# A change to a kernel

A Trainium2 kernel in raw Bass. Each change is traced through the code before it is run; then its result is given, and at the end why.

## The inputs

From the reference program:

~~~python
kernel_name = 'mk_macaron_d1_jaxref_r8_30e8dd'
_drawn_inputs = setup_inputs
def setup_inputs(seed: int=0):
    np.random.seed(seed)
    _w = jnp.asarray
    def _L0_attn_setup():
        import jax, jax.numpy as jnp
        import numpy as np
        B, T, D = (4, 256, 128)
        NUM_HEADS, HEAD_DIM = (16, 64)
        ROPE_THETA = 10000.0
        def precompute_freqs_cis(dim, max_seq_len, theta=10000.0):
            inv_freq = 1.0 / theta ** (jnp.arange(0, dim, 2, dtype=jnp.float32) / dim)
            freqs = jnp.outer(jnp.arange(max_seq_len, dtype=jnp.float32), inv_freq)
            return (jnp.cos(freqs), jnp.sin(freqs))
        def apply_rotary_emb(x, cos, sin):
            c = cos[None, None, :, :]
            s = sin[None, None, :, :]
            x1, x2 = jnp.split(x.astype(jnp.float32), 2, axis=-1)
            return jnp.concatenate([x1 * c - x2 * s, x1 * s + x2 * c], axis=-1).astype(x.dtype)
        key = jax.random.key(seed)
        ks = jax.random.split(key, 5)
        scale = 1.0 / np.sqrt(D)
        return {'x': jax.random.normal(ks[0], (B, T, D), dtype=jnp.float32), 'wq': jax.random.normal(ks[1], (NUM_HEADS * HEAD_DIM, D), dtype=jnp.float32) * scale, 'wk': jax.random.normal(ks[2], (NUM_HEADS * HEAD_DIM, D), dtype=jnp.float32) * scale, 'wv': jax.random.normal(ks[3], (NUM_HEADS * HEAD_DIM, D), dtype=jnp.float32) * scale, 'wo': jax.random.normal(ks[4], (D, NUM_HEADS * HEAD_DIM), dtype=jnp.float32) * scale}
    _L0_attn_in = _L0_attn_setup()
    def _L0_ffn_setup():
        import jax, jax.numpy as jnp
        import numpy as np
        DIM = 128
        HIDDEN = 384
        SCALE = 1.0 / 127.0
        def _dequant(w_int, dtype):
            return w_int.astype(dtype) * jnp.asarray(SCALE, dtype)
        key = jax.random.key(seed)
        k_x, k_g, k_u, k_d = jax.random.split(key, 4)
        x = jax.random.normal(k_x, (4, 256, DIM), dtype=jnp.float32)
        w_gate = jax.random.randint(k_g, (HIDDEN, DIM), -127, 128, dtype=jnp.int32)
        w_up = jax.random.randint(k_u, (HIDDEN, DIM), -127, 128, dtype=jnp.int32)
        w_down = jax.random.randint(k_d, (DIM, HIDDEN), -127, 128, dtype=jnp.int32)
        return {'x': x, 'w_gate': w_gate, 'w_up': w_up, 'w_down': w_down}
    _L0_ffn_in = _L0_ffn_setup()
    _d = {'L0_attn_x': _L0_attn_in['x'], 'L0_attn_wq': _L0_attn_in['wq'], 'L0_attn_wk': _L0_attn_in['wk'], 'L0_attn_wv': _L0_attn_in['wv'], 'L0_attn_wo': _L0_attn_in['wo'], 'L0_ffn_w_gate': _L0_ffn_in['w_gate'], 'L0_ffn_w_up': _L0_ffn_in['w_up'], 'L0_ffn_w_down': _L0_ffn_in['w_down']}
    _x0 = _d['L0_attn_x']
    _d['L0_attn_x'] = jax.random.normal(jax.random.fold_in(jax.random.key(seed), 1), (4, 1024, 128), dtype=_x0.dtype)
    del _x0
    return _d
def setup_inputs(seed=0):
    import zlib
    import numpy as np
    out = dict(_drawn_inputs(seed))
    spreads = {}
    factors = {'L0_attn_wq': 8.0, 'L0_attn_wk': 8.0, 'L0_attn_wv': 8.0, 'L0_attn_wo': 8.0}
    for name, (base, spread) in spreads.items():
        noise = np.random.default_rng([zlib.crc32(name.encode()), seed]).standard_normal(out[name].shape)
        drawn = base * np.exp(spread * noise) if base else spread * noise
        out[name] = jnp.asarray(drawn.astype(out[name].dtype))
    for name, factor in factors.items():
        out[name] = (out[name] * factor).astype(out[name].dtype)
    return out
~~~

## The kernel

This version passes the check below. Parts that the changes do not touch are left out, as marked.

~~~python
import concourse.bass as bass
from concourse import mybir
from collections import namedtuple
from contextlib import ExitStack
F32 = mybir.dt.float32
F32R = mybir.dt.float32r
BF16 = mybir.dt.bfloat16
INT32 = mybir.dt.int32
ACT = mybir.ActivationFunctionType
ALU = mybir.AluOpType
AX = mybir.AxisListType
BATCH, SEQ, DIM = 4, 1024, 128
HEADS, HEAD_DIM, HIDDEN = 16, 64, 384
# ... lines 14 to 18 left out
P = 128
CHUNK = 512
N_CHUNKS = TOKENS // CHUNK
FF_TILES = HIDDEN // P
PAIRS = HEADS // 2
ALL_PAIRS = BATCH * PAIRS
BLOCKS = SEQ // P
HALF = HEAD_DIM // 2
# ... lines 27 to 29 left out
def some(count):
    return not isinstance(count, int) or count > 0
def settle(engine):
    engine.nop(nofuse=True)
# ... lines 34 to 38 left out
def macaron_half(nc, tag, x, x_arrived, x_rest_arrived, weights, mean_of, eps_col, mem_a, mem_b, banks, xn_out,
                 x_out, stored, ahead):
    (gate_high, gate_low), (up_high, up_low), w_down = weights
    with ExitStack() as ctx:
        def sem(name):
            return ctx.enter_context(nc.semaphore(f"{tag}_{name}"))
        def sb(name, shape, dt=F32):
            return ctx.enter_context(nc.sbuf_tensor(f"{tag}_{name}", shape, dt))
# ... lines 47 to 56 left out
        high_done, low_done = sem("high_done"), sem("low_done")
# ... lines 58 to 70 left out
        def cols(c):
# ... lines 72 to 80 left out
        with nc.Block() as block:
# ... lines 82 to 295 left out
            def _(sp):
                def body(i):
                    for u in range(2):
                        c = 2 * i + u
                        if norm_b:
                            sp.wait_ge(xn_b_low_done, c + 1)
                            sp.dma_start(xn_out[:, :, cols(c)], xn_b_parts[u][:].bitcast(F32)).then_inc(stored[u], 16)
                        else:
                            sp.wait_ge(x_done, c + 1)
                            sp.dma_start(x_out[:, cols(c)], x[:, cols(c)]).then_inc(stored[u], 16)
                if norm_b:
                    for n in range(PAIRS // 2):
                        sp.wait_ge(w_low_done, n + 1)
                        for pair in (2 * n, 2 * n + 1):
                            sp.dma_start(ahead.w_out[pair], w_parts[:, pair, :, :].bitcast(F32)).then_inc(w_stored, 16)
                body(0)
                if norm_b:
                    sp.wait_ge(w_stored, 16 * PAIRS)
                    for u in range(2):
                        sp.wait_ge(stored[u], 16)
                    sp.dma_start(ahead.w_qk[:].bitcast(F32), ahead.w_out[0][:, :, 0:256]).then_inc(ahead.qk_loaded, 16)
                    sp.dma_start(ahead.w_v[:].bitcast(F32), ahead.w_out[0][:, :, 256:512]).then_inc(ahead.v_loaded, 16)
                    sp.dma_start(ahead.xn_cur[:].bitcast(F32), xn_out[:, :, 0:SEQ]).then_inc(ahead.xn_loaded, 16)
# ... lines 319 to 323 left out
def attention(nc, x, xn_dram, xn_stored, wo_pairs, ahead_of, cos, sin, tables_arrived, constants,
              probs_mem, v_stage, banks):
    ones64, tri_mask, ident, ident16, mask16 = constants
# ... lines 327 to 329 left out
    with ctx:
        def sb(name, shape, dt=F32):
            return ctx.enter_context(nc.sbuf_tensor(name, shape, dt))
# ... lines 333 to 354 stand in the diff
        probs = probs_mem[:].rearrange("p (s h c) -> p s h c", s=4, h=2)
# ... lines 356 to 369 stand in the diff
        scores_full, probs_done = sem("scores_full"), sem("probs_done")
        out_step, sum_step = sem("out_step"), sem("sum_step")
        norm_full, norm_free = sem("norm_full"), sem("norm_free")
        ln_sum_done, inv_done, head_done = sem("ln_sum_done"), sem("inv_done"), sem("head_done")
        STEPS = [(0, j) for j in (0, 1, 3, 2)] + [(1, j) for j in (0, 1, 7, 2, 6, 3, 5, 4)]
        LAST = [3, 11]
# ... lines 376 to 388 stand in the diff
        def proj_unit(p2, u, n):
            return 12 * p2 + 8 * u + n + 1
        def v_unit(quad, n):
            return 12 * quad + 4 + n + 1
        def sums_through(p, s):
# ... lines 394 to 409 stand in the diff
                        pe.wait_ge(xn_loaded, 16 * (p2 + 1))
                freed = proj_unit(p2, u, 0 if ahead else n) - 1
                if some(freed):
                    pe.wait_ge(proj_free, freed)
                out = (ahead_banks[n] if ahead else proj_bank)[:]
                w, xs = slice(t * P, (t + 1) * P), slice(c * CHUNK, (c + 1) * CHUNK)
                nc.tensor.matmul(out, w_qk[:, 0, w], xn_cur[:, 0, xs], start=True, stop=False)
                nc.tensor.matmul(out, w_qk[:, 0, w], xn_cur[:, 1, xs], start=False, stop=False)
                nc.tensor.matmul(out, w_qk[:, 1, w], xn_cur[:, 0, xs], start=False, stop=True).then_inc(proj_full, 1)
# ... lines 419 to 445 stand in the diff
                if some(2 * NS * p + 2 * s + h - 1):
                    pe.wait_ge(probs_done, 2 * NS * p + 2 * s + h - 1)
                nc.tensor.matmul(scores[h][:, x0:], k_hh[u][h][:, j * P:(j + 1) * P], q_hl[u][h][:, q], start=True, stop=False)
                if s in DIAG:
                    nc.tensor.matmul(scores[h][:, x0:x0 + P], ident16[:], mask16[:], start=False, stop=False)
                nc.tensor.matmul(scores[h][:, x0:], k_l1[u][h][:, j * P:(j + 1) * P], q_hm[u][h][:, q], start=False,
                                 stop=True).then_inc(scores_full, 1)
            def times_v(p, u, s):
                c, j = STEPS[s]
                x0 = first_col(s)
                if j == 0:
                    if some(2 * (p - 1) + c + 1):
                        pe.wait_ge(head_done, 2 * (p - 1) + c + 1)
                pe.wait_ge(probs_done, 2 * NS * p + 2 * s + 2)
                for h in range(2):
                    last = nc.tensor.matmul(out_bank[c][HEAD_DIM * h:HEAD_DIM * (h + 1), x0:],
                                            v_cur[:, u, j, HEAD_DIM * h:HEAD_DIM * (h + 1)], probs[:, s % SLOTS, h, x0:],
                                            start=(j == 0), stop=(s == LAST[c]))
                last.then_inc(out_step, 1)
            def sum_probs(p, c):
                pe.wait_ge(sum_step, sums_through(p, LAST[c]))
# ... lines 467 to 473 stand in the diff
                if c == 0:
                    pe.wait_ge(wo_loaded[u], 16 * (i + 1))
                pe.wait_ge(head_done, 2 * p + c + 1)
                pe.wait_ge(norm_free, 4 * p + 2 * c + 1)
                nc.tensor.matmul(norm_bank[:], wo_cur[:, u, :], head_out[:, c, :], start=True, stop=True).then_inc(norm_full, 1)
            def pair(i, u, first, last):
                p = 2 * i + u
                has_prev, has_next, has_next2 = not (first and u == 0), not (last and u == 1), not last
                for s in range(NS):
# ... lines 483 to 494 stand in the diff
                        times_v(p - 1, 1 - u, s - LAG + NS)
                    if s == 2 and has_prev:
                        sum_probs(p - 1, 1)
# ... lines 498 to 525 stand in the diff
                for u in range(2):
# ... lines 527 to 531 left out
            sum_probs(ALL_PAIRS - 1, 1)
# ... lines 533 to 557 stand in the diff
                    if some(copied0):
                        act.wait_ge(v_copied[0], copied0)
                    if some(copied1):
                        act.wait_ge(v_copied[1], copied1)
                nc.scalar.activation(v_stage[:, 2 * n:2 * n + 2, :], proj_bank[:].rearrange("p (b d) -> p b d", b=2),
                                     ACT.Copy).then_inc(proj_free, 1)
# ... lines 564 to 573 left out
            def invert(p, c):
                act.wait_ge(norm_full, 4 * p + 2 * c + 1)
                if some(2 * p + c):
                    act.wait_ge(inv_done, 2 * p + c)
                nc.scalar.activation(ln_sum[:], norm_bank[:], ACT.Ln).then_inc(norm_free, 1)
                act.wait_ge(norm_free, 4 * p + 2 * c + 1)
                if some(2 * (p - 1) + c + 1):
                    act.wait_ge(head_done, 2 * (p - 1) + c + 1)
                nc.scalar.activation(inv_sum[:, c, :], ln_sum[:], ACT.Exp, scale=-1.0).then_inc(inv_done, 1)
            def pair(i, u, first, last):
                p = 2 * i + u
                has_prev, has_next2 = not (first and u == 0), not last
# ... lines 586 to 610 stand in the diff
                for u in range(2):
# ... lines 612 to 614 left out
            invert(ALL_PAIRS - 1, 1)
# ... lines 616 to 662 stand in the diff
                dve.wait_ge(out_step, NS * p + LAST[c] + 1)
                if some(4 * (p - 1) + 2 * c + 2):
                    dve.wait_ge(norm_full, 4 * (p - 1) + 2 * c + 2)
                nc.vector.tensor_tensor(head_out[:, c, :], out_bank[c][:], inv_sum[:, c, :], ALU.mult).then_inc(head_done, 1)
            def add_to_x(p, batch, c):
                dve.wait_ge(norm_full, 4 * p + 2 * c + 2)
                cols = bass.ds(batch * SEQ + c * CHUNK, CHUNK)
                nc.vector.tensor_tensor(x[:, cols], norm_bank[:], x[:, cols], ALU.add).then_inc(norm_free, 1)
            def pair(i, u, first, last):
# ... lines 672 to 709 stand in the diff
                for u in range(2):
# ... lines 711 to 713 left out
            normalise(ALL_PAIRS - 1, 1)
# ... lines 715 to 726 stand in the diff
                if (c, j) == (1, 0):
                    return
                pool.wait_ge(probs_done, 2 * NS * p + 2 * s + 2)
                if j == 0 or (c, j) == (1, 1):
                    if some(4 * (p - 1) + 2 * c + 1):
# ... lines 732 to 734 left out
                if (c, j) == (0, 0):
# ... lines 736 to 742 stand in the diff
                        last = nc.gpsimd.tensor_tensor(acc[:, x0:], probs[:, (s - 1) % SLOTS, h, x0:], new, ALU.add)
                    else:
                        last = nc.gpsimd.tensor_tensor(acc[:, x0:], acc[:, x0:], new, ALU.add)
                last.then_inc(sum_step, 1)
# ... lines 747 to 762 stand in the diff
                for u in range(2):
# ... lines 764 to 767 left out
        def _(sp):
            def load_qk(w_index):
                sp.dma_start(w_qk[:].bitcast(F32), w_split[w_index][:, :, 0:256]).then_inc(qk_loaded, 16)
            def load_v_and_xn(w_index, batch):
                sp.dma_start(w_v[:].bitcast(F32), w_split[w_index][:, :, 256:512]).then_inc(v_loaded, 16)
# ... lines 773 to 805 stand in the diff
                    load_wo(1 - u, (2 * i + u + 1) % PAIRS)
# ... lines 807 to 826 stand in the diff
                for u in range(2):
# ... lines 828 to 832 left out
def macaron(nc, x_t, w_gate_t, w_up_t, w_down_t, w_qkv, wo_pairs, cos_d, sin_d, y_t):
    xn_dram = nc.dram_tensor("xn_scratch", [P, 2, TOKENS], F32, kind="Internal").ap()
    w_split = nc.dram_tensor("w_scratch", [PAIRS, P, 2, 512], F32, kind="Internal").ap()
    ctx = ExitStack()
    with ctx:
        def sb(name, shape, dt=F32):
            return ctx.enter_context(nc.sbuf_tensor(name, shape, dt))
# ... lines 840 to 842 left out
        cos, sin = sb("cos", [P, SEQ]), sb("sin", [P, SEQ])
        split_weights = [[sb(f"w_{n}_{part}", [P, HIDDEN], F32R) for part in ("high", "low")] for n in ("gate", "up")]
        w_down = sb("w_down", [P, FF_TILES, DIM])
        mean_of, eps_col = sb("mean_of", [P, P]), sb("eps_col", [P, 1])
        ones64, tri_mask, ident = sb("ones64", [P, HEAD_DIM]), sb("tri_mask", [P, CHUNK]), sb("ident", [P, P])
# ... lines 848 to 852 left out
        def sem(name):
            return ctx.enter_context(nc.semaphore(name))
        x_arrived, x_rest_arrived, tables_arrived = sem("x_arrived"), sem("x_rest_arrived"), sem("tables_arrived")
        w_arrived, qk_loaded, v_loaded, xn_loaded = (sem(n) for n in ("w_arrived", "qk_loaded", "v_loaded", "xn_loaded"))
        first_half = ctx.enter_context(ExitStack())
        w_plain = first_half.enter_context(nc.sbuf_tensor("w_plain", [P, PAIRS, 512], F32))
        ahead = Ahead(w_plain, w_arrived, w_split, w_qk, w_v, xn_cur, qk_loaded, v_loaded, xn_loaded)
        xn_stored, x_stored = ([sem(f"{n}_stored{u}") for u in range(2)] for n in ("xn", "x"))
        with ExitStack() as setup:
# ... lines 862 to 864 left out
            constants = setup.enter_context(nc.semaphore("constants"))
            dequantised, high_done, low_done = (setup.enter_context(nc.semaphore(n)) for n in (
                "dequantised", "w_high_done", "w_low_done"))
            with nc.Block() as block:
# ... lines 869 to 881 left out
                def _(dve):
# ... lines 883 to 889 left out
                    for n in range(2):
# ... lines 891 to 893 left out
                        high, low = split_weights[n]
# ... lines 895 to 898 left out
                    nc.vector.tensor_scalar(w_down[:].rearrange("p k d -> p (k d)"), w_int[2][:], DEQUANT, None,
                                            ALU.mult).then_inc(dequantised, 1)
# ... lines 901 to 921 left out
        attention(nc, x, xn_dram, xn_stored, wo_pairs, ahead, cos, sin, tables_arrived,
                  (ones64, tri_mask, ident, ident16, mask16), shared_a, v_stage, banks)
        macaron_half(nc, "second", x, None, None, weights, mean_of, eps_col, mem_a, mem_b, banks, None, y_t,
                     x_stored, None)
def kernel(L0_attn_x, L0_attn_wq, L0_attn_wk, L0_attn_wv, L0_attn_wo, L0_ffn_w_gate, L0_ffn_w_up, L0_ffn_w_down):
    import numpy as np
    import concourse.bacc as bacc
# ... lines 929 to 935 stand in the diff
    angles = np.outer(inv_freq, np.arange(SEQ, dtype=np.float32)).astype(np.float32)
    c, s = np.cos(angles).astype(np.float32), np.sin(angles).astype(np.float32)
    arrays = {
        "x_t": np.ascontiguousarray(np.asarray(L0_attn_x).reshape(TOKENS, DIM).T),
# ... lines 940 to 951 stand in the diff
    r = run_bass_kernel_spmd(nc, [arrays], core_ids=[0])
    return np.asarray(r.results[0]["y_t"]).T.reshape(BATCH, SEQ, DIM)
~~~

## The check

Each version is built for the chip and then run in the instruction-level simulator with its race detector on. The run must end, and the outputs must be finite and agree with the reference within bounds. A version can fail by a data race, a semaphore race, a deadlock, NaN or inf, wrong values, a read of memory that it has not written, or a refusal by the build. The simulator fills memory that was never written with NaN and refuses most reads of bytes that still belong to an earlier tile.

## Change 1, to the kernel above

~~~diff
--- before.py
+++ after.py
@@ -333,22 +333,19 @@
         def sem(name):
             return ctx.enter_context(nc.semaphore(name))
         wo_cur = sb("wo_cur", [P, 2, DIM])
-        high = [[sb(f"high_{t}{u}", [P, SEQ], F32R) for t in "qk"] for u in range(2)]
-        low = [[sb(f"low_{t}{u}", [P, SEQ], F32R) for t in "qk"] for u in range(2)]
+        parts = [sb(f"parts{u}", [P, 2, 2, SEQ], F32R) for u in range(2)]
         k_hh = [[sb(f"k_hh{u}{h}", [P, SEQ], F32R) for h in range(2)] for u in range(2)]
         q_hl = [[sb(f"q_hl{u}{h}", [P, SEQ], F32R) for h in range(2)] for u in range(2)]
         k_l1 = [[sb(f"k_l1{u}{h}", [HEAD_DIM + 1, SEQ], F32R) for h in range(2)] for u in range(2)]
         q_hm = [[sb(f"q_hm{u}{h}", [HEAD_DIM + 1, SEQ], F32R) for h in range(2)] for u in range(2)]
         v_cur = sb("v_cur", [P, 2, BLOCKS, P])
-        swapped = sb("swapped", [P, CHUNK])
-        t_cos = sb("t_cos", [P, CHUNK])
-        t_sin = sb("t_sin", [P, CHUNK])
-        rotated = sb("rotated", [P, CHUNK])
+        terms = sb("terms", [P, 4, CHUNK])
+        rotated = sb("rotated", [P, 2, CHUNK])
         max_scratch = sb("max_scratch", [P, CHUNK])
-        max_left = sb("max_left", [P, 2 * BLOCKS])
-        max_all = sb("max_all", [P, 2 * BLOCKS])
-        neg_max_rows = sb("neg_max_rows", [2 * BLOCKS, P], F32R)
-        psum_p = [[sb(f"psum_p{c}{h}", [P, CHUNK]) for h in range(2)] for c in range(2)]
+        max_left = sb("max_left", [P, BLOCKS])
+        max_all = [sb(f"max_all{c}", [P, P]) for c in range(2)]
+        neg_max_rows = [sb(f"neg_max_rows{c}", [BLOCKS, P], F32R) for c in range(2)]
+        psum_p = sb("psum_p", [P, 2, 2, CHUNK])
         ln_sum = sb("ln_sum", [P, CHUNK])
         inv_sum = sb("inv_sum", [P, 2, CHUNK])
         head_out = sb("head_out", [P, 2, CHUNK])
@@ -356,14 +353,16 @@
         scores, out_bank = banks[0:2], banks[2:4]
         max_bank, proj_bank, norm_bank = banks[4:6], banks[6], banks[7]
         ahead_banks = banks[0:4]
-        swapped_of, rotated_of = (swapped, inv_sum[:, 0, :]), (rotated, inv_sum[:, 1, :])
-        t_cos_of, t_sin_of = (t_cos, head_out[:, 0, :]), (t_sin, head_out[:, 1, :])
-        ones_done = sem("ones_done")
+        terms_of = (terms[:], psum_p[:].rearrange("p c h n -> p (c h) n"))
+        rotated_of = (rotated[:], head_out[:])
+        ones_done, zeros_done = sem("ones_done"), sem("zeros_done")
         wo_loaded = [sem(f"wo_loaded{u}") for u in range(2)]
-        filled = [sem(f"filled{u}") for u in range(2)]
+        filled_qk = [[sem(f"filled_qk{u}{c}") for c in range(2)] for u in range(2)]
+        filled_low = [sem(f"filled_low{u}") for u in range(2)]
+        max_sent = [[sem(f"max_sent{u}{c}") for c in range(2)] for u in range(2)]
         v_copied = [sem(f"v_copied{u}") for u in range(2)]
         proj_full, proj_free = sem("proj_full"), sem("proj_free")
-        swap_done, rope_done, add_done = sem("swap_done"), sem("rope_done"), sem("add_done")
+        rope_done, add_done = sem("rope_done"), sem("add_done")
         high_done, split_done = sem("high_done"), sem("split_done")
         max_full, max_free = sem("max_full"), sem("max_free")
         max_ready = sem("max_ready")
@@ -376,13 +375,17 @@
         NS = len(STEPS)
         DIAG = [s for s, (c, j) in enumerate(STEPS) if j >= 4 * c]
         SUMS = [s for s, (c, j) in enumerate(STEPS) if (c, j) != (1, 0)]
-        MAX_TILES = [(h, i, c) for h in range(2) for i in range(BLOCKS) for c in range(i // 4 + 1)]
-        NT = len(MAX_TILES) + 1
-        TILES_OF_STEP = [2, 4, 2, 4, 2, 4, 2, 4, 0, 0, 0, 0]
-        FIRST_TILE = [sum(TILES_OF_STEP[:s]) for s in range(len(STEPS))]
         LAG = 2
         SLOTS = 4
-        N_FILL = 16 * 14
+        MAX_UNITS = ([(0, h, i, 0) for h in range(2) for i in range(4)] + [(0, None, None, None)] +
+                     [(1, h, i, k) for h in range(2) for i in range(4, 8) for k in range(2)] + [(1, None, None, None)])
+        NT = len(MAX_UNITS)
+        ROWS_UNIT = [8, NT - 1]
+        MAX_AHEAD = {4: (0, 1), 5: (2, 3), 6: (5, 6), 7: (8, 9), 8: (11, 12), 9: (15, 16), 10: (18, 19), 11: (22, 23)}
+        MAX_BEHIND = {5: (4,), 6: (7,), 7: (10,), 8: (13, 14), 9: (17,), 10: (20, 21), 11: (24,)}
+        N_QK, N_LOW, N_SENT = 16 * 8, 16 * 4, 16 * 2
+        PROJ_AT = {0: 0, 1: 1, 2: 2, 3: 3}
+        V_AT = {(0, 5): 0, (0, 7): 1, (0, 9): 2, (0, 11): 3}
         def first_col(s):
             c, j = STEPS[s]
             return max(0, P * (j - 4 * c))
@@ -394,16 +397,11 @@
             return len(SUMS) * p + len([t for t in SUMS if t <= s])
         def sums_before(p, s, back):
             return sums_through(p, s - back) if s >= back else sums_through(p - 1, s - back + NS)
-        PROJ_AT = {1: 0, 3: 1, 5: 2, 7: 3}
-        ROPE_AT = {s + 1: n for s, n in PROJ_AT.items()}
-        HIGH_AT = {s + 2: n for s, n in PROJ_AT.items()}
-        SPLIT_AT = {s + 3: n for s, n in PROJ_AT.items()}
-        V_AT = {(0, 9): 0, (0, 10): 1, (0, 11): 2, (1, 0): 3}
         block = ctx.enter_context(nc.Block())
         @block.tensor
         def _(pe):
             def project(p2, u, n, ahead=False):
-                t, c = divmod(n, 2)
+                c, t = divmod(n, 2)
                 if n == 0:
                     pe.wait_ge(qk_loaded, 16 * (2 * p2 + u + 1))
                     if u == 0:
@@ -419,27 +417,29 @@
             def project_v(quad, n):
                 if n == 0:
                     pe.wait_ge(v_loaded, 16 * (quad + 1))
-                if some(v_unit(quad, n) - 1):
-                    pe.wait_ge(proj_free, v_unit(quad, n) - 1)
+                pe.wait_ge(proj_free, v_unit(quad, n) - 1)
                 for b in range(2):
                     out, keys = proj_bank[:, 256 * b:256 * (b + 1)], slice((2 * n + b) * P, (2 * n + b + 1) * P)
                     nc.tensor.matmul(out, xn_cur[:, 0, keys], w_v[:, 0, :], start=True, stop=False)
                     nc.tensor.matmul(out, xn_cur[:, 0, keys], w_v[:, 1, :], start=False, stop=False)
                     last = nc.tensor.matmul(out, xn_cur[:, 1, keys], w_v[:, 0, :], start=False, stop=True)
                 last.then_inc(proj_full, 1)
-            def max_tile(p, u, k):
-                h, i, c = MAX_TILES[k]
-                w = CHUNK if c < i // 4 else P * (i % 4 + 1)
-                if some(NT * p + k - 1 + (k == 0)):
-                    pe.wait_ge(max_free, NT * p + k - 1 + (k == 0))
-                rows = slice(HEAD_DIM * h, HEAD_DIM * (h + 1))
-                nc.tensor.matmul(max_bank[k % 2][:, 0:w], high[u][0][rows, i * P:(i + 1) * P],
-                                 high[u][1][rows, c * CHUNK:c * CHUNK + w], start=True, stop=True).then_inc(max_full, 1)
-            def max_to_rows(p):
-                pe.wait_ge(max_ready, p + 1)
-                pe.wait_ge(max_free, NT * p + NT - 2)
-                nc.tensor.matmul(max_bank[0][0:2 * BLOCKS, 0:P], max_all[:], ident[:], start=True, stop=True).then_inc(max_full, 1)
-            def score(p, u, s, h):
+            def max_unit(p, i, u, k):
+                c, h, q, keys = MAX_UNITS[k]
+                if k in (0, ROWS_UNIT[0] + 1):
+                    pe.wait_ge(filled_qk[u][c], N_QK * (i + 1))
+                if k in ROWS_UNIT:
+                    pe.wait_ge(max_free, NT * p + k)
+                    if c == 1:
+                        pe.wait_ge(max_ready, p + 1)
+                    nc.tensor.transpose(max_bank[k % 2][:, 0:P], max_all[c][:], ident[:]).then_inc(max_full, 1)
+                else:
+                    if some(NT * p + k - 1):
+                        pe.wait_ge(max_free, NT * p + k - 1)
+                    w = CHUNK if keys < c else P * (q % 4 + 1)
+                    nc.tensor.matmul(max_bank[k % 2][:, 0:w], q_hl[u][h][:, q * P:(q + 1) * P],
+                                     k_hh[u][h][:, keys * CHUNK:keys * CHUNK + w], start=True, stop=True).then_inc(max_full, 1)
+            def score(p, i, u, s, h):
                 c, j = STEPS[s]
                 x0 = first_col(s)
                 q = slice(c * CHUNK + x0, (c + 1) * CHUNK)
@@ -467,7 +467,7 @@
                 if some(4 * p + 2 * c):
                     pe.wait_ge(norm_free, 4 * p + 2 * c)
                 for h in range(2):
-                    last = nc.tensor.matmul(norm_bank[HEAD_DIM * h:HEAD_DIM * (h + 1), :], ones64[:], psum_p[c][h][:],
+                    last = nc.tensor.matmul(norm_bank[HEAD_DIM * h:HEAD_DIM * (h + 1), :], ones64[:], psum_p[:, c, h, :],
                                             start=True, stop=True)
                 last.then_inc(norm_full, 1)
             def project_out(p, i, u, c):
@@ -483,12 +483,24 @@
                     if s == 0:
                         if first:
                             pe.wait_ge(ones_done, 4)
-                        pe.wait_ge(filled[u], N_FILL * (i + 1))
+                        pe.wait_ge(filled_low[u], N_LOW * (i + 1))
                         pe.wait_ge(v_copied[u], 16 * (i + 1))
-                    if s == 0 and has_next:
-                        pe.wait_ge(split_done, 4 * (p + 2))
+                        pe.wait_ge(max_sent[u][0], N_SENT * (i + 1))
+                    if s == 4:
+                        pe.wait_ge(max_sent[u][1], N_SENT * (i + 1))
                     for h in range(2):
-                        score(p, u, s, h)
+                        score(p, i, u, s, h)
+                    if s == 1 and has_prev:
+                        max_unit(p, i, u, ROWS_UNIT[1])
+                    if s in PROJ_AT and has_next2:
+                        project(i + 1, u, PROJ_AT[s])
+                    if has_next:
+                        for k in MAX_AHEAD.get(s, ()):
+                            max_unit(p + 1, i + u, 1 - u, k)
+                    if s == 4 and has_prev:
+                        project_out(p - 1, i - 1 + u, 1 - u, 1)
+                    if s == 8:
+                        project_out(p, i, u, 0)
                     if s >= LAG:
                         times_v(p, u, s - LAG)
                     elif has_prev:
@@ -498,28 +510,19 @@
                     if s == 6:
                         sum_probs(p, 0)
                     if has_next:
-                        for k in range(TILES_OF_STEP[s]):
-                            max_tile(p + 1, 1 - u, FIRST_TILE[s] + k)
-                    if s in PROJ_AT and has_next2:
-                        project(i + 1, u, PROJ_AT[s])
-                    if s == 4 and has_prev:
-                        project_out(p - 1, i - 1 + u, 1 - u, 1)
-                    if s == 8:
-                        project_out(p, i, u, 0)
+                        for k in MAX_BEHIND.get(s, ()):
+                            max_unit(p + 1, i + u, 1 - u, k)
                     if (u, s) in V_AT and has_next2:
                         project_v(i + 1, V_AT[u, s])
-                    if s == 8 and has_next:
-                        max_to_rows(p + 1)
             for n in range(4):
                 project(0, 0, n, ahead=True)
-            pe.wait_ge(split_done, 4)
-            for k in range(NT - 1):
-                max_tile(0, 0, k)
-                if k % 3 == 1 and k < 12:
-                    project_v(0, k // 3)
-                elif k % 3 == 1:
-                    project(0, 1, k // 3 - 4, ahead=True)
-            max_to_rows(0)
+            for n in range(4):
+                project_v(0, n)
+            for n in range(4):
+                project(0, 1, n, ahead=True)
+            pe.wait_ge(zeros_done, 2)
+            for k in range(NT):
+                max_unit(0, 0, 0, k)
             for u in range(2):
                 pair(0, u, True, False)
             with pe.Fori(1, ALL_PAIRS // 2 - 1) as i:
@@ -533,25 +536,18 @@
             project_out(ALL_PAIRS - 1, ALL_PAIRS // 2 - 1, 1, 1)
         @block.scalar
         def _(act):
-            def swap(p2, u, n, ahead=False):
-                act.wait_ge(proj_full, proj_unit(p2, u, n))
-                used = 4 * (2 * p2 + u) + n - ahead
-                if some(used):
-                    act.wait_ge(rope_done, used)
-                bank = ahead_banks[n] if ahead else proj_bank
-                for g in range(4):
-                    src = slice(HALF * (g ^ 1), HALF * (g ^ 1) + HALF)
-                    last = nc.scalar.activation(swapped_of[ahead and n % 2][HALF * g:HALF * (g + 1), :], bank[src, :], ACT.Copy)
-                last.then_inc(swap_done, 1)
-            def round_high(p2, u, n, ahead=False):
-                t, c = divmod(n, 2)
-                m = 4 * (2 * p2 + u) + n
-                if n == 0:
-                    if some(N_FILL * p2):
-                        act.wait_ge(filled[u], N_FILL * p2)
-                act.wait_ge(add_done, m + 1)
-                nc.scalar.activation(high[u][t][:, c * CHUNK:(c + 1) * CHUNK], rotated_of[ahead and n % 2][:],
-                                     ACT.Copy).then_inc(high_done, 1)
+            def round_high(p2, u, c, ahead=False):
+                m = 4 * (2 * p2 + u) + 2 * c
+                b = ahead and c
+                if c == 0:
+                    if some(N_QK * p2):
+                        act.wait_ge(filled_qk[u][0], N_QK * p2)
+                        act.wait_ge(filled_qk[u][1], N_QK * p2)
+                        act.wait_ge(filled_low[u], N_LOW * p2)
+                for t in range(2):
+                    act.wait_ge(add_done, m + t + 1)
+                    nc.scalar.activation(parts[u][:, 0, t, c * CHUNK:(c + 1) * CHUNK], rotated_of[b][:, t, :],
+                                         ACT.Copy).then_inc(high_done, 1)
             def keep_v(quad, n, copied0, copied1):
                 act.wait_ge(proj_full, v_unit(quad, n))
                 if n == 0:
@@ -586,25 +582,22 @@
                 for s in range(NS):
                     for h in range(2):
                         exponentials(p, s, h)
-                    if s in HIGH_AT and has_next2:
-                        round_high(i + 1, u, HIGH_AT[s])
-                    if s in PROJ_AT and has_next2:
-                        swap(i + 1, u, PROJ_AT[s])
+                    if s == 3 and has_next2:
+                        round_high(i + 1, u, 0)
+                    if s == 5 and has_next2:
+                        round_high(i + 1, u, 1)
                     if s == 2 and has_prev:
                         invert(p - 1, 1)
                     if s == 6:
                         invert(p, 0)
                     if (u, s) in V_AT and has_next2:
                         keep_v(i + 1, V_AT[u, s], 16 * (i + 1), 16 * (i + 1))
-            for u in range(2):
-                for n in range(5):
-                    if n < 4:
-                        swap(0, u, n, ahead=True)
-                    if n > 0:
-                        round_high(0, u, n - 1, ahead=True)
-                if u == 0:
-                    for n in range(4):
-                        keep_v(0, n, 0, 0)
+            for c in range(2):
+                round_high(0, 0, c, ahead=True)
+            for n in range(4):
+                keep_v(0, n, 0, 0)
+            for c in range(2):
+                round_high(0, 1, c, ahead=True)
             for u in range(2):
                 pair(0, u, True, False)
             with act.Fori(1, ALL_PAIRS // 2 - 1) as i:
@@ -616,47 +609,49 @@
         @block.vector
         def _(dve):
             def rope(p2, u, n, ahead=False):
-                c, b = n % 2, ahead and n % 2
+                c, t = divmod(n, 2)
                 m = 4 * (2 * p2 + u) + n
-                dve.wait_ge(swap_done, m + 1)
-                if some(m - ahead):
-                    dve.wait_ge(add_done, m - ahead)
+                b = ahead and c
+                cols = slice(c * CHUNK, (c + 1) * CHUNK)
+                dve.wait_ge(proj_full, proj_unit(p2, u, n))
+                used = m - t - (2 if ahead else 0)
+                if some(used):
+                    dve.wait_ge(add_done, used)
                 bank = ahead_banks[n] if ahead else proj_bank
-                nc.vector.tensor_tensor(t_cos_of[b][:], bank[:], cos[:, c * CHUNK:(c + 1) * CHUNK], ALU.mult).then_inc(proj_free, 1)
-                nc.vector.tensor_tensor(t_sin_of[b][:], swapped_of[b][:], sin[:, c * CHUNK:(c + 1) * CHUNK],
-                                        ALU.mult).then_inc(rope_done, 1)
-            def split(p2, u, n, ahead=False):
-                t, c = divmod(n, 2)
-                m = 4 * (2 * p2 + u) + n
+                by_cos, by_sin = (0, 2) if t == 0 else (3, 1)
+                nc.vector.tensor_tensor(terms_of[b][:, by_cos, :], bank[:], cos[:, cols], ALU.mult)
+                nc.vector.tensor_tensor(terms_of[b][:, by_sin, :], bank[:], sin[:, cols], ALU.mult).then_inc(rope_done, 1).then_inc(proj_free, 1)
+            def split(p2, u, c, ahead=False):
+                m = 4 * (2 * p2 + u) + 2 * c
                 cols = slice(c * CHUNK, (c + 1) * CHUNK)
-                rotated = rotated_of[ahead and n % 2]
-                dve.wait_ge(high_done, m + 1)
-                nc.vector.tensor_tensor(low[u][t][:, cols], rotated[:], high[u][t][:, cols].bitcast(F32),
-                                        ALU.subtract).then_inc(split_done, 1)
+                for t in range(2):
+                    dve.wait_ge(high_done, m + t + 1)
+                    nc.vector.tensor_tensor(parts[u][:, 1, t, cols], rotated_of[ahead and c][:, t, :],
+                                            parts[u][:, 0, t, cols].bitcast(F32), ALU.subtract).then_inc(split_done, 1)
             def max_of(p, k):
-                h, i, c = MAX_TILES[k]
+                c, h, q, keys = MAX_UNITS[k]
                 dve.wait_ge(max_full, NT * p + k + 1)
-                col = slice(BLOCKS * h + i, BLOCKS * h + i + 1)
-                if c < i // 4:
+                col = slice(4 * h + q % 4, 4 * h + q % 4 + 1)
+                if keys < c:
                     nc.vector.reduce_max(max_left[:, col], max_bank[k % 2][:], AX.X).then_inc(max_free, 1)
                 else:
-                    w = P * (i % 4 + 1)
-                    if k:
+                    w = P * (q % 4 + 1)
+                    if some(NT * p + k):
                         dve.wait_ge(max_free, NT * p + k)
                     settle(dve)
                     nc.vector.tensor_tensor_reduce(out=max_scratch[:, 0:w], in0=max_bank[k % 2][:, 0:w],
                                                    in1=tri_mask[:, CHUNK - w:], scale=1.0, scalar=-3e38, op0=ALU.add,
-                                                   op1=ALU.max, accum_out=max_all[:, col]).then_inc(max_free, 1)
+                                                   op1=ALU.max, accum_out=max_all[c][:, col]).then_inc(max_free, 1)
             def join_max(p):
                 dve.wait_ge(max_free, NT * p + NT - 1)
-                both = max_all[:].rearrange("p (h i) -> p h i", h=2)[:, :, 4:]
-                left = max_left[:].rearrange("p (h i) -> p h i", h=2)[:, :, 4:]
-                nc.vector.tensor_tensor(both, both, left, ALU.max).then_inc(max_ready, 1)
-            def negate_rows(p, i, u):
-                dve.wait_ge(max_full, NT * p + NT)
-                if some(N_FILL * (i + u)):
-                    dve.wait_ge(filled[1 - u], N_FILL * (i + u))
-                nc.vector.tensor_scalar(neg_max_rows[:], max_bank[0][0:2 * BLOCKS, 0:P], -1.0, None,
+                nc.vector.tensor_tensor(max_all[1][:, 0:BLOCKS], max_all[1][:, 0:BLOCKS], max_left[:],
+                                        ALU.max).then_inc(max_ready, 1)
+            def negate_rows(p, i, u, c):
+                k = ROWS_UNIT[c]
+                dve.wait_ge(max_full, NT * p + k + 1)
+                if some(N_SENT * (i - 1 + u)):
+                    dve.wait_ge(max_sent[1 - u][c], N_SENT * (i + u))
+                nc.vector.tensor_scalar(neg_max_rows[c][:], max_bank[k % 2][0:BLOCKS, 0:P], -1.0, None,
                                         ALU.mult).then_inc(max_free, 1)
             def normalise(p, c):
                 dve.wait_ge(inv_done, 2 * p + c + 1)
@@ -672,38 +667,51 @@
                 p = 2 * i + u
                 has_prev, has_next, has_next2 = not (first and u == 0), not (last and u == 1), not last
                 for s in range(NS):
+                    if s == 1 and has_prev:
+                        join_max(p)
+                        negate_rows(p, i, u, 1)
+                    if s in PROJ_AT and has_next2:
+                        rope(i + 1, u, PROJ_AT[s])
                     if has_next:
-                        for k in range(TILES_OF_STEP[s]):
-                            max_of(p + 1, FIRST_TILE[s] + k)
-                    if s == 8 and has_next:
-                        join_max(p + 1)
-                    if s == 9 and has_next:
-                        negate_rows(p + 1, i + u, 1 - u)
+                        for k in MAX_AHEAD.get(s, ()):
+                            if k == ROWS_UNIT[0]:
+                                negate_rows(p + 1, i + u, 1 - u, 0)
+                            else:
+                                max_of(p + 1, k)
                     if s == 3 and has_prev:
                         normalise(p - 1, 1)
+                    if s == 3 and has_next2:
+                        split(i + 1, u, 0)
+                    if s == 5 and has_prev:
+                        add_to_x(p - 1, (2 * i + u - 1) // PAIRS, 1)
+                    if s == 5 and has_next2:
+                        split(i + 1, u, 1)
                     if s == 7:
                         normalise(p, 0)
-                    if s in SPLIT_AT and has_next2:
-                        split(i + 1, u, SPLIT_AT[s])
-                    if s in ROPE_AT and has_next2:
-                        rope(i + 1, u, ROPE_AT[s])
-                    if s == 5 and has_prev:
-                        add_to_x(p - 1, (2 * i + u - 1) // PAIRS, 1)
                     if s == 9:
                         add_to_x(p, i // (PAIRS // 2), 0)
+                    if has_next:
+                        for k in MAX_BEHIND.get(s, ()):
+                            max_of(p + 1, k)
             def rotate_ahead(u):
-                rope(0, u, 0, ahead=True)
-                for n in range(1, 4):
+                for n in range(4):
                     rope(0, u, n, ahead=True)
-                    split(0, u, n - 1, ahead=True)
-                split(0, u, 3, ahead=True)
+                    if n == 2:
+                        split(0, u, 0, ahead=True)
+                split(0, u, 1, ahead=True)
+            for c in range(2):
+                nc.vector.memset(max_all[c][:], 0.0).then_inc(zeros_done, 1)
             dve.wait_ge(tables_arrived, 32)
             rotate_ahead(0)
-            for k in range(NT - 1):
-                max_of(0, k)
-            join_max(0)
-            negate_rows(0, 0, 0)
             rotate_ahead(1)
+            dve.wait_ge(zeros_done, 2)
+            for k in range(NT):
+                if k == ROWS_UNIT[1]:
+                    join_max(0)
+                if k in ROWS_UNIT:
+                    negate_rows(0, 0, 0, MAX_UNITS[k][0])
+                else:
+                    max_of(0, k)
             for u in range(2):
                 pair(0, u, True, False)
             with dve.Fori(1, ALL_PAIRS // 2 - 1) as i:
@@ -715,12 +723,16 @@
             add_to_x(ALL_PAIRS - 1, BATCH - 1, 1)
         @block.gpsimd
         def _(pool):
-            def add_terms(p2, u, n, ahead=False):
-                m, b = 4 * (2 * p2 + u) + n, ahead and n % 2
-                pool.wait_ge(rope_done, m + 1)
-                if some(m - ahead):
-                    pool.wait_ge(split_done, m - ahead)
-                nc.gpsimd.tensor_tensor(rotated_of[b][:], t_cos_of[b][:], t_sin_of[b][:], ALU.add).then_inc(add_done, 1)
+            def add_terms(p2, u, c, ahead=False):
+                m, b = 4 * (2 * p2 + u) + 2 * c, ahead and c
+                for t in range(2):
+                    pool.wait_ge(rope_done, m + 2)
+                    used = m + t - (2 if ahead else 0)
+                    if some(used):
+                        pool.wait_ge(split_done, used)
+                    settle(pool)
+                    nc.gpsimd.tensor_tensor(rotated_of[b][:, t, :], terms_of[b][:, 2 * t, :], terms_of[b][:, 2 * t + 1, :],
+                                            ALU.subtract if t == 0 else ALU.add).then_inc(add_done, 1)
             def add_probs(p, s):
                 c, j = STEPS[s]
                 x0 = first_col(s)
@@ -736,7 +748,7 @@
                     settle(pool)
                 for h in range(2):
                     new = probs[:, s % SLOTS, h, x0:]
-                    acc = psum_p[c][h]
+                    acc = psum_p[:, c, h, :]
                     if (c, j) == (0, 0):
                         last = nc.gpsimd.tensor_copy(acc[:, 0:P], new[:, 0:P])
                     elif j == 1:
@@ -747,16 +759,18 @@
             def pair(i, u, last):
                 p = 2 * i + u
                 for s in range(NS):
-                    if s in ROPE_AT and not last:
-                        add_terms(i + 1, u, ROPE_AT[s])
+                    if s == 2 and not last:
+                        add_terms(i + 1, u, 0)
+                    if s == 4 and not last:
+                        add_terms(i + 1, u, 1)
                     add_probs(p, s)
             for u in range(2):
                 for h in range(2):
                     nc.gpsimd.memset(k_l1[u][h][HEAD_DIM:HEAD_DIM + 1, :].bitcast(F32), 1.0).then_inc(ones_done, 1)
             pool.wait_ge(ones_done, 4)
             for u in range(2):
-                for n in range(4):
-                    add_terms(0, u, n, ahead=True)
+                for c in range(2):
+                    add_terms(0, u, c, ahead=True)
             for u in range(2):
                 pair(0, u, False)
             with pool.Fori(1, ALL_PAIRS // 2 - 1) as i:
@@ -773,33 +787,48 @@
                 sp.dma_start(xn_cur[:].bitcast(F32), xn_dram[:, :, bass.ds(batch * SEQ, SEQ)]).then_inc(xn_loaded, 16)
             def load_wo(u, w_index):
                 sp.dma_start(wo_cur[:, u, :], wo_pairs[w_index]).then_inc(wo_loaded[u], 16)
-            def fill(p, u):
-                (qh, kh), (ql, kl) = high[u], low[u]
+            def rows_of(u, head, part, cols):
+                rows = slice(HALF * head, HALF * (head + 1))
+                return parts[u][rows, part, :, cols].bitcast(F32)
+            def fill_qk(u, c):
+                cols = slice(c * CHUNK, (c + 1) * CHUNK)
+                for h in range(2):
+                    for part in range(2):
+                        to = slice(HEAD_DIM * part, HEAD_DIM * (part + 1))
+                        sp.dma_start(q_hl[u][h][to, cols].bitcast(F32), rows_of(u, h, part, cols)).then_inc(filled_qk[u][c], 16)
+                        sp.dma_start(k_hh[u][h][to, cols].bitcast(F32), rows_of(u, 2 + h, 0, cols)).then_inc(filled_qk[u][c], 16)
+            def fill_low(u):
+                cols = slice(0, SEQ)
+                for h in range(2):
+                    sp.dma_start(k_l1[u][h][0:HEAD_DIM, :].bitcast(F32), rows_of(u, 2 + h, 1, cols)).then_inc(filled_low[u], 16)
+                    sp.dma_start(q_hm[u][h][0:HEAD_DIM, :].bitcast(F32), rows_of(u, h, 0, cols)).then_inc(filled_low[u], 16)
+            def may_fill(p):
                 sp.wait_ge(split_done, 4 * p + 4)
                 settle(sp)
                 if some(2 * NS * (p - 1)):
                     sp.wait_ge(scores_full, 2 * NS * (p - 1))
-                for h in range(2):
-                    rows = slice(HEAD_DIM * h, HEAD_DIM * (h + 1))
-                    for dst, src in ((k_hh[u][h][0:HEAD_DIM, :], kh), (k_hh[u][h][HEAD_DIM:P, :], kh),
-                                     (q_hl[u][h][0:HEAD_DIM, :], qh), (q_hl[u][h][HEAD_DIM:P, :], ql),
-                                     (k_l1[u][h][0:HEAD_DIM, :], kl), (q_hm[u][h][0:HEAD_DIM, :], qh)):
-                        sp.dma_start(dst.bitcast(F32), src[rows, :].bitcast(F32)).then_inc(filled[u], 16)
             def copy_v(p, quad, u):
                 sp.wait_ge(proj_free, v_unit(quad, 3))
                 settle(sp)
                 if some(NS * (p - 1)):
                     sp.wait_ge(out_step, NS * (p - 1))
                 sp.dma_start(v_cur[:, u, :, :], v_stage[:, :, u * P:(u + 1) * P]).then_inc(v_copied[u], 16)
-            def send_max(p, u):
-                sp.wait_ge(max_free, NT * (p + 1))
+            def send_max(p, u, c):
+                sp.wait_ge(max_free, NT * p + ROWS_UNIT[c] + 1)
                 for h in range(2):
-                    sp.dma_start(q_hm[u][h][HEAD_DIM:HEAD_DIM + 1, :].bitcast(F32),
-                                 neg_max_rows[BLOCKS * h:BLOCKS * (h + 1), :].bitcast(F32)).then_inc(filled[u], 16)
+                    sp.dma_start(q_hm[u][h][HEAD_DIM:HEAD_DIM + 1, c * CHUNK:(c + 1) * CHUNK].bitcast(F32),
+                                 neg_max_rows[c][4 * h:4 * (h + 1), :].bitcast(F32)).then_inc(max_sent[u][c], 16)
             def pair(i, u, first, last):
                 p = 2 * i + u
-                if not (last and u == 1):
-                    fill(p + 1, 1 - u)
+                has_next = not (last and u == 1)
+                if has_next:
+                    may_fill(p + 1)
+                    fill_qk(1 - u, 0)
+                if not (first and u == 0):
+                    send_max(p, u, 1)
+                if has_next:
+                    fill_qk(1 - u, 1)
+                    fill_low(1 - u)
                     copy_v(p + 1, i + u, 1 - u)
                     if not (first and u == 0):
                         sp.wait_ge(norm_full, 4 * (p - 1) + 4)
@@ -807,20 +836,24 @@
                     if not (last or (last is None and u == 1)):
                         sp.wait_ge(proj_full, proj_unit(i + 1, u, 3))
                         load_qk((2 * i + u + 3) % PAIRS)
-                    send_max(p + 1, 1 - u)
                     if u == 1 and not (last or last is None):
                         load_v_and_xn((2 * i + 4) % PAIRS, (2 * i + 4) // PAIRS)
+                    send_max(p + 1, 1 - u, 0)
             load_wo(0, 0)
             sp.wait_ge(proj_full, proj_unit(0, 0, 3))
             load_qk(1)
-            fill(0, 0)
+            may_fill(0)
+            for c in range(2):
+                fill_qk(0, c)
+            fill_low(0)
             copy_v(0, 0, 0)
-            send_max(0, 0)
             for u in range(2):
                 sp.wait_ge(xn_stored[u], 16 * N_CHUNKS // 2)
             sp.wait_ge(proj_full, proj_unit(0, 1, 3))
             load_qk(2)
             load_v_and_xn(2, 0)
+            for c in range(2):
+                send_max(0, 0, c)
             for u in range(2):
                 pair(0, u, True, False)
             with sp.Fori(1, ALL_PAIRS // 2 - 2) as i:
@@ -929,7 +962,8 @@
     from concourse.bass_utils import run_bass_kernel_spmd
     def per_pair(w, heads):
         return np.asarray(w).reshape(-1, heads * HEAD_DIM, DIM).transpose(0, 2, 1)
-    wq, wk = per_pair(L0_attn_wq, 2), per_pair(L0_attn_wk, 2)
+    wq, wk = (np.asarray(w).reshape(PAIRS, 2, 2, HALF, DIM) for w in (L0_attn_wq, L0_attn_wk))
+    wqk = np.stack([wq, wk], axis=1).transpose(0, 5, 3, 1, 2, 4).reshape(PAIRS, DIM, 4 * HEAD_DIM)
     wv = np.repeat(per_pair(L0_attn_wv, 4), 2, axis=0)
     w_down = np.asarray(L0_ffn_w_down).T.reshape(FF_TILES, P, DIM).transpose(1, 0, 2).reshape(P, HIDDEN)
     inv_freq = (np.float32(1.0) / np.float32(ROPE_THETA) ** (np.arange(0, HEAD_DIM, 2, dtype=np.float32) / np.float32(HEAD_DIM)))
@@ -940,12 +974,12 @@
         "w_gate_t": np.ascontiguousarray(np.asarray(L0_ffn_w_gate).T),
         "w_up_t": np.ascontiguousarray(np.asarray(L0_ffn_w_up).T),
         "w_down_t": np.ascontiguousarray(w_down),
-        "w_qkv": np.ascontiguousarray(np.concatenate([wq, wk, wv], axis=2).transpose(1, 0, 2)),
+        "w_qkv": np.ascontiguousarray(np.concatenate([wqk, wv], axis=2).transpose(1, 0, 2)),
         "wo_pairs": np.ascontiguousarray(np.asarray(L0_attn_wo).T.reshape(PAIRS, P, DIM)),
         "cos_d": np.ascontiguousarray(np.concatenate([c, c, c, c])),
-        "sin_d": np.ascontiguousarray(np.concatenate([-s, s, -s, s])),
+        "sin_d": np.ascontiguousarray(np.concatenate([s, s, s, s])),
     }
-    nc = bacc.Bacc("TRN2", target_bir_lowering=False, num_devices=1)
+    nc = bacc.Bacc("TRN2", target_bir_lowering=False, num_devices=1, dynamic_dma_scratch_size=1024)
     args = [nc.dram_tensor(n, a.shape, mybir.dt.from_np(a.dtype), kind="ExternalInput").ap() for n, a in arrays.items()]
     y_t = nc.dram_tensor("y_t", [P, TOKENS], F32, kind="ExternalOutput").ap()
     macaron(nc, *args, y_t)
~~~

### Trace

1. The diff, hunk by hunk.
- Allocations: `high`/`low` become `parts[u]` [P,2,2,SEQ]. `swapped`, `t_cos`, `t_sin` become `terms` [P,4,CHUNK]. `rotated` becomes [P,2,CHUNK]. `max_all` is two [P,P] tiles, `neg_max_rows` two [8,P] tiles, and `psum_p` one tile.
- Semaphores: `filled` splits into `filled_qk`, `filled_low`, `max_sent`. `swap_done` goes and `zeros_done` comes.
- Tables: `MAX_UNITS` (NT = 26), `ROWS_UNIT` = [8, 25], `MAX_AHEAD`, `MAX_BEHIND`, `PROJ_AT` = steps 0..3, `V_AT`.
- PE: projection order is now `c, t = divmod(n, 2)`, with new max units and transposes.
- ACT: `swap` is removed and `round_high` goes per c.
- DVE: new `rope`, `split`, `max_of`, `join_max`, `negate_rows` and step order.
- Pool: `add_terms` goes per c, two adds over t.
- SP: `fill_qk`, `fill_low`, `may_fill`, `send_max` per c.
- Host: column order of the q/k weights, sign of `sin_d`, DMA scratch size.

2. Rotation arithmetic. The transpose (0,5,3,1,2,4) gives columns [half][q/k][head][32], so t=0 is x1 and t=1 is x2, with partitions q0,q1,k0,k1. `by_cos, by_sin = (0, 2) if t == 0 else (3, 1)` gives terms 0 = x1·cos, 2 = x1·sin, 3 = x2·cos, 1 = x2·sin. The adds make term 0 − term 1 and term 2 + term 3, which is the reference rotation. `sin_d` with four positive copies matches. Closed.

3. Do the fills pair up q and k? `rows_of` is (32,2,512) in `fill_qk` and (32,2,1024) in `fill_low`, against a destination of 64 rows. Elements in order put row 2r+t at source partition r, half t. The order is the same for q and k, so the dot product is unchanged. Both sides step partitions in dim 0 only, which the Trainium skill's DMA page requires. Closed.

4. Max units. Units 0-7 are c=0, 8 is rows, 9-24 are c=1, 25 is rows. The two step tables, read together, issue 0,1 | 2,3,4 | 5,6,7 | 8,9,10 | 11-14 | 15-17 | 18-21 | 22-24, with 25 at s=1 of the next pair. `max_free` waits of NT·p+k−1 free the bank of unit k−2, and 26 is even, so bank parity holds over pairs. Unused columns of `max_all` are zeroed, and PE waits `zeros_done` 2 before the transpose. Closed.

5. Does the guard `some(N_SENT * (i - 1 + u))` skip a needed wait? For `negate_rows(1, 0, 1, 0)` it evaluates 0, so DVE does not wait for the send of pair 0. The unit it reads, 8 of pair 1, is issued by PE at s=7 of pair 0, after PE's `max_sent[0][0]` wait at s=0, and DVE waits `max_full` on it. For `negate_rows(1, 0, 1, 1)`, PE has passed `max_sent[0][1]` at s=4 of pair 0. Both are ordered through PE.

6. Counts left by the prologue. `rotate_ahead(0)` and `(1)` run eight ropes and eight splits, so `rope_done` = 8 and `split_done` = 8. Pool runs 2·2·2 = 8 adds, so `add_done` = 8. Does the prologue itself proceed? With ahead, the rope waits for m−t−2: u=0 needs 0 or less, u=1 needs 2 for n=0,1 and 4 for n=2,3. Adds wait for m+t−2: u=0, c=1, t=1 needs 1, given by `split(0, 0, 0)` after rope 2. For u=1: c=0 needs 2 and 3; c=1 needs 4 and 5, where 5 is the first split of u=1, c=0, which DVE reaches before needing any later add. The prologue passes.

7. First trip of the steady schedule: `pair(0, 0, True, False)`, with `rope(1, 0, n)`, so 4·(2·1+0) = 8.
- DVE s=0, n=0: m=8, t=0, `used = m - t` = 8. `add_done` is 8. Passes, `rope_done` 9.
- DVE s=1, n=1: m=9, t=1, used 8. Passes, `rope_done` 10.
- DVE s=2, n=2: m=10, t=0, used 10. DVE waits `add_done` ≥ 10, since n=2 overwrites terms 0 and 2.

8. Who brings `add_done` to 10? Pool at s=2 runs `add_terms(1, 0, 0)` with m=8.
- t=0: `rope_done` ≥ 10 holds; `used = m + t` = 8; `split_done` is 8. The add runs and `add_done` becomes 9.
- t=1: `used = m + t` = 9; Pool waits `split_done` ≥ 9.

9. Who brings `split_done` to 9? Only `split`, through `.then_inc(split_done, 1)`. Eight were spent in the prologue. The ninth is t=0 of `split(1, 0, 0)`, reached by `if s == 3 and has_next2: split(i + 1, u, 0)`. On DVE that stands after the s=2 line `rope(i + 1, u, PROJ_AT[s])`. DVE is stopped there on `add_done` ≥ 10.

10. Could another order untie it? DVE's stream is in order, so the s=3 split cannot pass the s=2 wait. Pool's second add is the only source of the tenth `add_done`. ACT's `round_high(1, 0, 0)` at s=3 can serve its t=0 copy (`add_done` ≥ 9) and raise `high_done` to 9, but the split that reads it is behind DVE's wait. The cycle is: DVE rope n=2 → Pool add c=0, t=1 → DVE split c=0, t=0 → DVE rope n=2. It holds on every schedule.

11. Is the Pool count a needed one? The previous reader of `rotated[:, 1, :]` is the split numbered m+t−1 = 8, already done. Waiting for m+t = 9 demands the split of this same c at t=0. In the prologue the −2 and the second buffer hid this, as step 6 shows. For a later pair P the same wait reads 4P+1 against DVE's 4P+2, so the cycle would recur.

12. Remaining places. V order: units 5-8 of each quad fall at (0,5), (0,7), (0,9), (0,11), between the two projections, matching `v_unit`. `copy_v` waits for unit 3, which is now issued in the even pair. In `rope`, the cosine product has no increment of its own, but the sine product follows it in the Vector engine's FIFO. Two `then_inc` on one instruction: the Trainium skill does not say whether that has a limit. SBUF grows by about 5 KiB per partition and the DMA scratch argument is set to 1024; the total cannot be formed because allocations are left out.

13. Weighing. Values, banks and transfers close. The deadlock of steps 7-10 is certain, is met in the first attention pair, and rests on printed lines only. A refusal by the build over the double increment or space is possible but unsupported. The forecast is a hang between the Vector engine and Pool.

Verdict before the run: it deadlocks (chance of passing: 4 in 100).

### Result

The version was refused by the build.

~~~text
AssertionError: I-3594: 2 semaphore updates (rope_done, proj_free) on one instruction; bass accepts 1. The compiler would reject proj_free. Put proj_free on a later instruction.
  line 609, in attention: @block.vector
  line 705, in _: rotate_ahead(0)
  line 698, in rotate_ahead: rope(0, u, n, ahead=True)
  line 623, in rope: nc.vector.tensor_tensor(terms_of[b][:, by_sin, :], bank[:], sin[:, cols], ALU.mult).then_inc(rope_done, 1).then_inc(proj_free, 1)
~~~

## Trying a fix

The message reports two semaphore updates, `rope_done` and `proj_free`, on one instruction, where one is accepted. It stops at the sine product of `rope(0, u, n, ahead=True)`; the change put both there when it took `proj_free` off the cosine product. That product cannot carry it back: the sine product now reads the bank too. A repair must announce both reads and both writes with one update. Each projection after the prologue waits for its predecessor's `proj_free`, and the prologue's ropes count in DVE order, so Pool can wait for `proj_unit(p2, u, 2 * c + 1)`; `rope_done` becomes unnecessary. No other printed instruction has two updates. Steps 8 to 11 show a second fault: `used = m + t` asks for a split behind the waiting rope. The slots' previous readers need only `m`.

~~~diff
--- before.py
+++ after.py
@@ -363,5 +363,5 @@
         v_copied = [sem(f"v_copied{u}") for u in range(2)]
         proj_full, proj_free = sem("proj_full"), sem("proj_free")
-        rope_done, add_done = sem("rope_done"), sem("add_done")
+        add_done = sem("add_done")
         high_done, split_done = sem("high_done"), sem("split_done")
         max_full, max_free = sem("max_full"), sem("max_free")
@@ -621,5 +621,5 @@
                 by_cos, by_sin = (0, 2) if t == 0 else (3, 1)
                 nc.vector.tensor_tensor(terms_of[b][:, by_cos, :], bank[:], cos[:, cols], ALU.mult)
-                nc.vector.tensor_tensor(terms_of[b][:, by_sin, :], bank[:], sin[:, cols], ALU.mult).then_inc(rope_done, 1).then_inc(proj_free, 1)
+                nc.vector.tensor_tensor(terms_of[b][:, by_sin, :], bank[:], sin[:, cols], ALU.mult).then_inc(proj_free, 1)
             def split(p2, u, c, ahead=False):
                 m = 4 * (2 * p2 + u) + 2 * c
@@ -727,6 +727,6 @@
                 m, b = 4 * (2 * p2 + u) + 2 * c, ahead and c
                 for t in range(2):
-                    pool.wait_ge(rope_done, m + 2)
-                    used = m + t - (2 if ahead else 0)
+                    pool.wait_ge(proj_free, proj_unit(p2, u, 2 * c + 1))
+                    used = m - (2 if ahead else 0)
                     if some(used):
                         pool.wait_ge(split_done, used)
~~~

The sine product carries one update, and `proj_free` tells Pool that both ropes of a half are finished. For pair 2 Pool waits for 8 splits before either add, so `add_done` reaches 10 and the rope of n=2 proceeds. In the prologue, 2 back is enough because the halves use separate buffers. The new risk is `proj_free` rising from two engines, but the projection order fixes its sequence. The Pool and SP blocks, never built so far, may still hide a fault; a pass is likelier. Chance of passing: 77 in 100.

The patched version passed the check.

The run confirms that the build accepts the patched version, though it was not run on a chip, and that the check ends without a deadlock or a race. The patch cures the faults for the check and adds no order beyond need: Pool already waited for both ropes of a half. It gives up only `rope_done`. Announcing everything with one update was a choice, not a necessity: the message itself offers a later instruction for `proj_free`. The new `used` was not tested alone, so the run does not prove that the old count would have hung.

## Why change 1 failed

The rule comes from the build's message: a compute instruction in raw Bass, such as this sine product, accepts one semaphore update. Before the change, `proj_free` stood on the cosine product and `rope_done` on the sine product, one update each.

The second fault has its own rule: a wait for a buffer's last reader must count that reader, and may count a later one only where that one can come while the waiter stands still. In the steady schedule, after its first half, the reader before `rotated[:, t, :]` is written again is split number m + t - 1. In that first half it is number 5 + t, since splits 7 and 8 read `head_out`. So m covers both values of t.

On a chip. The build refuses this version, so no program exists and nothing reaches a chip.

The trace in hindsight. Step 12 went wrong. It saw the two `then_inc` calls and moved on without settling whether the build takes them, and step 13 called a refusal possible but unsupported. The printed lines gave a cue: `t_cos_of` and `t_sin_of` were written by products with one update each, and the diff chained two for the first time. A refusal by the build also comes before any deadlock in a run, so it had to be weighed first.

Steps 6 to 10 recount correctly: eight prologue splits, Pool asking for 9, DVE asking for 10. Step 11 names the wrong reader: split 8 reads `head_out`, and on this first trip the last reader of `rotated[:, 1, :]` is split 6. Its conclusion that 9 is more than needed stands. That hang was never run, because the refusal came first. The patched version lowers the wait to 8 and passes, which fits those steps. Step 12's space figure also holds, at 5,536 bytes of growth per partition before the scratch setting.

To carry over. When a change adds a semaphore update to a raw Bass instruction, whatever it announces, count the `then_inc` calls on that instruction, since the builder accepts one. Rank that refusal ahead of any deadlock found in the waits.
